# A change to a kernel

A Trainium2 kernel in raw Bass. Each change is traced through the code before it is run; then its result is given, and at the end why.

## The inputs

From the reference program:

~~~python
kernel_name = 'mk_decoder_postln_d1_seqx_r4_0bc2cd'
~~~

The reference program's inputs, by name, type and shape:

~~~text
x: float32 [32, 112, 256]
ctx_1024: float32 [32, 375, 256]
mask_BxS2_bf1: bool [32, 375]
L0_attn_W_in: float32 [256, 256]
L0_attn_Kx: float32 [128, 1, 3]
L0_attn_Kz: float32 [128, 1, 3]
L0_attn_W_xproj: float32 [32, 128]
L0_attn_W_dt: float32 [128, 16]
L0_attn_b_dt: float32 [128]
L0_attn_A_log: float32 [128, 8]
L0_attn_D: float32 [128]
L0_attn_W_out: float32 [256, 256]
L0_xattn_Wq: float32 [256, 1024]
L0_xattn_Wk: float32 [256, 1024]
L0_xattn_Wv: float32 [256, 1024]
L0_xattn_Wo: float32 [1024, 256]
L0_xattn_inv_temp: float32 [16]
L0_ffn_Wr: float32 [256, 8]
L0_ffn_br: float32 [8]
L0_ffn_W1: float32 [8, 256, 1024]
L0_ffn_b1: float32 [8, 1024]
L0_ffn_W2: float32 [8, 1024, 256]
L0_ffn_b2: float32 [8, 256]
~~~

## The kernel

This version passes the check below. Parts that the changes do not touch are left out, as marked.

~~~python
from contextlib import ExitStack
import concourse.bass as bass
from concourse import mybir
F32 = mybir.dt.float32
BF16 = mybir.dt.bfloat16
I32 = mybir.dt.int32
U8 = mybir.dt.uint8
ALU = mybir.AluOpType
ACT = mybir.ActivationFunctionType
AX_X = mybir.AxisListType.X
B, T, C = 32, 112, 256
S2 = 375
KC = C // 128
INNER, NSTATE, RANK, TAPS = 128, 8, 16, 3
# ... lines 15 to 20 stand in the diff
SC, NSC = 125, 3
TOPK = 32
E = 8
N = B * T
HID = 1024
HM = HID // 128
CAP = N * 2 // E
NT = CAP // 128
HALF = CAP // 2
CX = C + 2
TB = -(-KC * NT // 4)
NOWHERE = 1 << 20
SEL_STEP, VAL_STEP, COUNT_STEP = 14, 15, 19
GONE = -3e38
LN_EPS = 1e-5
CLIP_LO, CLIP_HI = 1e-4, 1.0
SOFTPLUS_CAP = 10.0
def wait_apart(eng, met, *waits):
    waits = [(sem, value if isinstance(value, int) else eng.to_reg(value)) for sem, value in waits]
    eng.wait_ge(met, 1)
    for sem, value in waits:
        eng.wait_ge(sem, value)
def decoder_kernel(nc, out, ins):
    ctx = ExitStack()
    with ctx:
        def sb(name, shape, dt=F32):
            return ctx.enter_context(nc.sbuf_tensor(name, shape, dt))
        xres = sb("xres", [T, B + 1, CX])
        ident_sb = sb("ident_sb", [128, 128])
        logits = sb("logits", [T, B, E])
# ... lines 51 to 62 stand in the diff
            return ctx.enter_context(nc.sbuf_tensor("m_" + name, shape, dt))
        def ps(name, shape, dt=F32):
            return ctx.enter_context(nc.psum_tensor("m_" + name, shape, dt))
        def sem(name):
# ... lines 67 to 92 stand in the diff
        mv = sb("mv", [T, GB, 2])
        veps = sb("veps", [T, GB])
# ... lines 95 to 309 stand in the diff
        def sb(name, shape, dt=F32):
            return ctx.enter_context(nc.sbuf_tensor("x_" + name, shape, dt))
        def ps(name, shape, dt=F32):
            return ctx.enter_context(nc.psum_tensor("x_" + name, shape, dt))
        def sem(name):
            return ctx.enter_context(nc.semaphore("x_" + name))
        wq = sb("wq", [128, KC, INNERX])
        wk = sb("wk", [128, KC, INNERX])
        wv = sb("wv", [128, KC, INNERX])
        wo = sb("wo", [128, PAIRS, C])
        wr = sb("wr", [128, KC, E])
        br_sb = sb("br_sb", [T, E])
# ... lines 322 to 326 left out
        xT = sb("xT_att", [128, KC, T])
# ... lines 328 to 342 left out
        summed = sb("summed_att", [T, C])
        stats = sb("stats_att", [T, 6])
        mv = sb("mv_att", [T, 2])
        veps = sb("veps_att", [T, 1])
        rstd = sb("rstd_att", [T, 1])
# ... lines 348 to 353 left out
        o_ps = ps("o_ps", [T, 2, 512])
        w_ps = ps("w_ps", [128, 2, 512])
        loaded = sem("att_loaded")
# ... lines 357 to 359 left out
        half_done = sem("att_half_done")
# ... lines 361 to 364 left out
        nmax_done, exp_done, kept_done, p_done = sem("nmax_done"), sem("exp_done"), sem("kept_done"), sem("p_done")
# ... lines 366 to 368 left out
        sum_done, stats_done, mv_done = sem("sum_done"), sem("stats_done_att"), sem("mv_done_att")
        veps_done, rstd_done, x2_done = sem("veps_done_att"), sem("rstd_done_att"), sem("x2_done")
        x2T_done, x2T_copied = sem("x2T_done"), sem("x2T_copied")
        stage_done, x2_kept = sem("stage_done"), sem("x2_kept")
        lg_done, lg_copied = sem("lg_done"), sem("lg_copied")
        LOADS = 16 * 9
        scale = float(DH) ** -0.5
        def run(eng, batch, lead_in, lead_out):
            lead_in((0, 0, 0))
            batch((0, 0, 0), (1, 0, 1), False, True)
            with eng.Fori(0, B // 2 - 1) as i:
                batch((2 * i + 1, i, 1), (2 * i + 2, i + 1, 0), True, True)
                batch((2 * i + 2, i + 1, 0), (2 * i + 3, i + 1, 1), True, True)
            batch((B - 1, B // 2 - 1, 1), (B, B // 2, 0), True, False)
            lead_out((B - 1, B // 2 - 1, 1))
        block = ctx.enter_context(nc.Block())
        @block.sync
        def _(sp):
            sp.dma_start(mask_u8[:], mask).then_inc(loaded, 16)
            sp.dma_start(wq[:], Wq.rearrange("(k p) e -> p k e", p=128)).then_inc(loaded, 16)
            sp.dma_start(temp[:], inv_temp.rearrange("(a h) -> a h", a=1).to_broadcast([128, H])).then_inc(loaded, 16)
            sp.dma_start(wk[:], Wk.rearrange("(k p) e -> p k e", p=128)).then_inc(loaded, 16)
            sp.dma_start(pick[:], mask_pick).then_inc(loaded, 16)
            sp.dma_start(wv[:], Wv.rearrange("(k p) e -> p k e", p=128)).then_inc(loaded, 16)
            sp.dma_start(wo[:], Wo.rearrange("(k p) e -> p k e", p=128)).then_inc(loaded, 16)
            sp.dma_start(wr[:], Wr.rearrange("(k p) e -> p k e", p=128)).then_inc(loaded, 16)
            sp.dma_start(br_sb[:], br.rearrange("(a h) -> a h", a=1).to_broadcast([T, E])).then_inc(loaded, 16)
            src = ctxT.rearrange("b (k p) s -> b p k s", p=128)
            for b in range(2):
                sp.dma_start(ctx_sb[b][:], src[b]).then_inc(ctx_loaded[b], 16)
            with sp.Fori(0, B // 2 - 1) as i:
                for p in range(2):
                    sp.wait_ge(loaded, LOADS)
                    sp.wait_ge(v_done, (2 * i + p) * PAIRS + PAIRS)
                    sp.dma_start(ctx_sb[p][:], src[bass.ds(2 * i + p + 2, 1)].rearrange("b p k s -> p (b k) s")).then_inc(
                        ctx_loaded[p], 16)
# ... lines 405 to 574 left out
        def _(act):
# ... lines 576 to 594 left out
            def prob_copy(b, p, hh):
                n, _, _ = b
# ... lines 597 to 601 left out
            def score_copy(b, p, hh):
                n, _, _ = b
# ... lines 604 to 608 left out
            def exps(b, p, hh):
                n, _, _ = b
                h = 2 * p + hh
                act.wait_ge(nmax_done, n * H + h + 1)
                if not (isinstance(n, int) and n == 0 and h < 4):
                    act.wait_ge(pT_done, n * H + (h - 3))
                act.activation(prob[:, h % 4, :], s_sb[:, h % 4, :], ACT.Exp, bias=nmax[:, h % 4:h % 4 + 1], scale=scale,
                               accum_out=full_sum[:, h:h + 1]).then_inc(exp_done, 1)
            def out_copy(b, half):
                n, _, _ = b
                act.wait_ge(oT_done, n * 2 + half + 1)
                if not (isinstance(n, int) and n == 0):
                    act.wait_ge(wo_done, n)
                act.activation(oT[:, 4 * half:4 * half + 4, :].rearrange("p q t -> p (q t)"), w_ps[:, 1, 0:4 * T],
                               ACT.Copy).then_inc(oT_copied, 1)
# ... lines 624 to 630 stand in the diff
            def lead_in(b):
                x_copy(0)
                for p in range(PAIRS):
                    keys_queries(b, p)
                    if p > 1:
                        values(b, p - 2)
                x_copy(1)
                score_copy(b, 0, 0)
# ... lines 639 to 691 left out
            def norm(n):
                pool.wait_ge(veps_done, n + 1)
                pool.tensor_tensor(rstd[:], veps[:], neghalf[:], ALU.pow).then_inc(rstd_done, 1)
# ... lines 695 to 744 left out
        def _(dve):
            def half_out(b, half, part):
                n, _, _ = b
# ... lines 748 to 764 left out
            def residual(b, part):
                n, _, _ = b
                xr = xres[:, bass.ds(n, 1), 0:C].rearrange("p b c -> p (b c)")
                if part == 0:
                    dve.wait_ge(wo_done, n + 1)
                    dve.tensor_tensor(summed[:], w_ps[0:T, 1, 0:C], xr, ALU.add).then_inc(sum_done, 1)
                if part == 1:
                    dve.wait_ge(sum_done, n + 1)
                    dve.bn_stats(stats[:], summed[:]).then_inc(stats_done, 1)
                if part == 2:
                    dve.wait_ge(wq_done, 1)
                    dve.wait_ge(stats_done, n + 1)
                    dve.bn_aggr(mv[:], stats[:]).then_inc(mv_done, 1)
                if part == 3:
                    dve.wait_ge(mv_done, n + 1)
# ... lines 780 to 787 stand in the diff
                dve.wait_ge(lg_done, n + 1)
                dve.tensor_tensor(logits[:, bass.ds(n, 1), :].rearrange("p b e -> p (b e)"), w_ps[0:T, 1, 0:E], br_sb[:],
                                  ALU.add).then_inc(lg_copied, 1)
            def before(b):
                return (b[0] - 1, None, None)
            def lead_in(b):
                dve.memset(v[:, :, :, DH:DH + 1], 1.0)
                dve.memset(mask_bias[:], 0.0).then_inc(masked, 1)
                dve.wait_ge(masked, 1)
                dve.wait_ge(loaded, LOADS)
                dve.tensor_scalar(mask_bias[0:B, :], mask_u8[:], 1.0, 1e30, ALU.subtract, ALU.mult).then_inc(masked, 1)
                for k in range(KC):
                    w = wq[:, k, :].rearrange("p (h d) -> p h d", h=H)
                    last = dve.tensor_tensor(w, w, temp[:].unsqueeze(2).to_broadcast([128, H, DH]), ALU.mult)
                last.then_inc(wq_done, 1)
            def batch(b, nb, has_prev, has_next):
                n = b[0]
                for j in range(PAIRS):
                    for r in range(TOPK // 8):
                        for hh in range(2):
                            h = 2 * j + hh
                            src = s_sb[:, h % 4, :] if r == 0 else work[:, hh, :]
# ... lines 810 to 842 left out
def expert_phase(nc, xres, logits, ident_sb, lower, W1, b1T, W2, b2, fin, xg, out):
    ctx = ExitStack()
    with ctx:
        def sb(name, shape, dt=F32):
            return ctx.enter_context(nc.sbuf_tensor("e_" + name, shape, dt))
        def ps(name, shape, dt=F32):
            return ctx.enter_context(nc.psum_tensor("e_" + name, shape, dt))
        def sem(name):
            return ctx.enter_context(nc.semaphore("e_" + name))
# ... lines 852 to 858 left out
        sel = sb("sel", [T, B, E], BF16)
# ... lines 860 to 878 left out
        ysum = sb("ysum_e", [128, 2, C])
        yrow = [sb(f"yrow{i}", [128, NT, C]) for i in range(2)]
        part = [sb(f"part{i}", [T, 2, GB, C]) for i in range(2)]
        stats = sb("stats_e", [T, GB, 6])
        mv = sb("mv_e", [T, GB, 2])
        veps = sb("veps_e", [T, GB])
        rstd = sb("rstd_e", [T, GB])
        neghalf = sb("neghalf_e", [T, GB])
        t_ps = ps("t_ps", [128, 2, 512])
        h_ps = ps("h_ps_e", [128, 4, 512])
        y_ps = ps("y_ps", [128, 2, 512])
# ... lines 890 to 892 left out
        exp_done = sem("gate_exp_done")
# ... lines 894 to 899 left out
        h_done, h_copied = sem("h_done_e"), sem("h_copied")
        y_done, y_added, y_scaled = sem("y_done_e"), sem("y_added"), sem("y_scaled")
# ... lines 902 to 904 left out
        stats_done, mv_done, veps_done, rstd_done = sem("stats_done_e"), sem("mv_done_e"), sem("veps_done_e"), sem("rstd_done_e")
        norm_done = sem("norm_done_e")
        o_sent = [sem(f"o_sent{i}") for i in range(2)]
        block = ctx.enter_context(nc.Block())
# ... lines 909 to 1058 left out
        def _(dve):
# ... lines 1060 to 1063 left out
            def step(ins):
                ins.then_inc(d, 1)
                n[0] += 1
                dve.wait_ge(d, n[0])
# ... lines 1068 to 1131 left out
            for g in range(GROUPS):
                pt = part[g % 2]
                xr = xres[:, g * GB:(g + 1) * GB, 0:C]
# ... lines 1135 to 1137 left out
                dve.tensor_tensor(pt[:, 0], pt[:, 0], xr, ALU.add).then_inc(add2_done, 1)
                dve.wait_ge(add2_done, g + 1)
                for b in range(GB):
                    last = dve.bn_stats(stats[:, b, :], pt[:, 0, b, :])
                last.then_inc(stats_done, 1)
                dve.wait_ge(stats_done, g + 1)
                for b in range(GB):
                    last = dve.bn_aggr(mv[:, b, :], stats[:, b, :])
                last.then_inc(mv_done, 1)
                dve.wait_ge(mv_done, g + 1)
                dve.tensor_scalar(veps[:], mv[:, :, 1], LN_EPS, None, ALU.add).then_inc(veps_done, 1)
                dve.wait_ge(rstd_done, g + 1)
# ... lines 1150 to 1175 stand in the diff
    from concourse import bacc
    from concourse.bass_utils import run_bass_kernel_spmd
    a = {k: np.asarray(v) for k, v in inputs.items()}
    tri = np.triu(np.ones((T, T)), 1)
# ... lines 1180 to 1188 stand in the diff
        "W_inT": a["L0_attn_W_in"].T,
        "Kx": a["L0_attn_Kx"],
        "Kz": a["L0_attn_Kz"],
        "W_xprojT": a["L0_attn_W_xproj"].T,
        "W_dtT": a["L0_attn_W_dt"].T,
        "b_dt": a["L0_attn_b_dt"],
        "A_log": a["L0_attn_A_log"],
        "D": a["L0_attn_D"],
        "W_outT": a["L0_attn_W_out"].T,
        "ctxT": a["ctx_1024"].transpose(0, 2, 1),
        "mask": a["mask_BxS2_bf1"].view(np.uint8),
# ... lines 1200 to 1216 left out
    feeds, ins = {}, {}
    for name, value in arrays.items():
        value = np.ascontiguousarray(value)
        feeds[f"in_{name}"] = value
        ins[name] = nc.dram_tensor(f"in_{name}", value.shape, mybir.dt.from_np(value.dtype), kind="ExternalInput").ap()
# ... lines 1222 to 1225 left out
~~~

## The check

Each version is built for the chip and then run in the instruction-level simulator with its race detector on. The run must end, and the outputs must be finite and agree with the reference within bounds. A version can fail by a data race, a semaphore race, a deadlock, NaN or inf, wrong values, a read of memory that it has not written, or a refusal by the build. The simulator fills memory that was never written with NaN and refuses most reads of bytes that still belong to an earlier tile.

## Change 1, to the kernel above

~~~diff
--- before.py
+++ after.py
@@ -15,6 +15,8 @@
 GB = 4
 GROUPS = B // GB
 GT = GB * T
+DT_AT, BC_AT, BC_ROWS = 32, (0, 64, 96), 112
+BLANK_ROWS = 8
 H, DH = 16, 64
 INNERX = H * DH
 PAIRS = H // 2
@@ -51,12 +53,11 @@
         fin = nc.dram_tensor("fin", [2 * N, C], F32).ap()
         xg = nc.dram_tensor("xg", [E * CAP, CX], F32).ap()
         state_space_phase(nc, xres, ident_sb, ins["xT"], ins["x"], ins["W_inT"], ins["Kx"], ins["Kz"], ins["W_xprojT"],
-                          ins["W_dtT"], ins["b_dt"], ins["A_log"], ins["D"], ins["W_outT"], ins["rows_sel"], ins["ident"])
-        clear_phase(nc, fin, xg)
+                          ins["W_dtT"], ins["b_dt"], ins["A_log"], ins["D"], ins["W_outT"], ins["rows_sel"], ins["ident"], fin, xg)
         attention_phase(nc, xres, logits, ident_sb, ins["ctxT"], ins["mask"], ins["mask_pick"], ins["Wq"], ins["Wk"], ins["Wv"],
                         ins["Wo"], ins["inv_temp"], ins["Wr"], ins["br"])
         expert_phase(nc, xres, logits, ident_sb, ins["lower"], ins["W1"], ins["b1T"], ins["W2"], ins["b2"], fin, xg, out)
-def state_space_phase(nc, xres, ident_sb, xT, x, W_inT, Kx, Kz, W_xprojT, W_dtT, b_dt, A_log, D, W_outT, rows_sel, ident):
+def state_space_phase(nc, xres, ident_sb, xT, x, W_inT, Kx, Kz, W_xprojT, W_dtT, b_dt, A_log, D, W_outT, rows_sel, ident, fin, xg):
     ctx = ExitStack()
     with ctx:
         def sb(name, shape, dt=F32):
@@ -67,26 +68,30 @@
             return ctx.enter_context(nc.semaphore("m_" + name))
         w_in = sb("w_in", [128, KC, 2 * INNER])
         w_xp = sb("w_xp", [INNER, RANK + 2 * NSTATE])
-        w_dt = sb("w_dt", [RANK, INNER])
+        w_rep = sb("w_rep", [INNER, BC_ROWS])
+        w_dt = sb("w_dt", [DT_AT + RANK, INNER])
         w_out = sb("w_out", [INNER, 2, C])
         taps = sb("taps", [INNER, 2, TAPS])
         bdt = sb("bdt", [INNER, 1])
         skip = sb("skip", [INNER, 1])
+        dskip = sb("dskip", [INNER, INNER])
         alog = sb("alog", [INNER, NSTATE])
         aneg = sb("aneg", [INNER, NSTATE])
-        atmp = sb("atmp", [INNER, 3, NSTATE])
-        sel = sb("sel", [2 * NSTATE, 2 * NSTATE, 128])
-        bc_sign = sb("bc_sign", [2 * NSTATE, 1])
-        xt = sb("xt", [128, KC, GT])
+        atmp = sb("atmp", [INNER, 2, NSTATE])
+        sel = sb("sel", [BC_ROWS, 2 * NSTATE, 128], BF16)
+        bc_sign = sb("bc_sign", [BC_ROWS, 1])
+        blank = sb("blank", [128, BLANK_ROWS, CX])
+        xt = [sb(f"xt{i}", [128, KC, GT]) for i in range(2)]
         pad = sb("pad", [INNER, 2, GB, T + 2])
         conv = sb("conv", [INNER, 2, GT])
-        xz = sb("xz", [INNER, 2, GT])
-        dt_sb = sb("dt_sb", [RANK, GT])
-        bc_sb = sb("bc_sb", [2 * NSTATE, GT])
+        xz = [sb(f"xz{i}", [INNER, 2, GT]) for i in range(2)]
+        dt_sb = sb("dt_sb", [DT_AT + RANK, GT])
+        bc = sb("bc", [BC_ROWS, GT])
+        bc_rest = sb("bc_rest", [BC_ROWS, GT])
+        bc_parts = [sb(f"bc_parts{i}", [BC_ROWS, GT], BF16) for i in range(2)]
         dl = sb("dl", [INNER, 4, GT])
-        decay = sb("decay", [INNER, NSTATE, GT])
+        decay = [sb(f"decay{i}", [INNER, NSTATE, GT]) for i in range(2)]
         drive = sb("drive", [INNER, NSTATE, GT])
-        ysum = sb("ysum", [INNER, GT])
         y = sb("y", [INNER, GT])
         stats = sb("stats", [T, GB, 6])
         summed = sb("summed", [T, GB, C])
@@ -95,215 +100,381 @@
         rstd = sb("rstd", [T, GB])
         neghalf = sb("neghalf", [T, GB])
         h_ps = ps("h_ps", [128, 2, 512])
-        p_ps = ps("p_ps", [128, 2, 512])
-        row_ps = ps("row_ps", [128, 4, 512])
+        p_ps = ps("p_ps", [128, 512])
+        row_ps = ps("row_ps", [128, 2, 512])
+        y_ps = ps("y_ps", [128, 512])
+        o_ps = ps("o_ps", [T, 2, 512])
         loaded = sem("weights_loaded")
-        x_loaded = sem("x_loaded")
-        ready = sem("setup_ready")
-        a_step = sem("a_step")
-        half_done = sem("half_done")
-        h_done = sem("h_done")
-        pad_done = sem("pad_done")
-        taps_done = sem("taps_done")
-        conv_done = sem("conv_done")
-        xz_done = sem("xz_done")
-        proj_done = sem("proj_done")
-        dtbc_done = sem("dtbc_done")
-        draw_done = sem("draw_done")
-        dcap_done = sem("dcap_done")
-        exp_done = sem("exp_done")
-        log_done = sem("log_done")
-        um_done = sem("um_done")
-        dfix_done = sem("dfix_done")
-        dsum_done = sem("dsum_done")
-        delta_done = sem("delta_done")
-        decay_done = sem("decay_done")
-        row_done = sem("row_done")
-        row_used = sem("row_used")
-        clip_done = sem("clip_done")
-        drive_done = sem("drive_done")
-        starts_done = sem("starts_done")
-        scan_done = sem("scan_done")
-        reduce_done = sem("reduce_done")
-        y_done = sem("y_done")
-        out_done = sem("out_done")
-        res_done = sem("res_done")
-        stats_done = sem("stats_done")
-        mv_done = sem("mv_done")
-        veps_done = sem("veps_done")
-        rstd_done = sem("rstd_done")
-        norm_done = sem("norm_done")
-        LOADS = 14
+        x_loaded = [sem(f"x_loaded{i}") for i in range(2)]
+        ready, a_step, half_done, set_done = sem("setup_ready"), sem("a_step"), sem("half_done"), sem("set_done")
+        blank_done, cleared = sem("blank_done"), sem("cleared")
+        h_done, pad_done, taps_done, conv_done = sem("h_done"), sem("pad_done"), sem("taps_done"), sem("conv_done")
+        xz_done, proj_done, bc_done, dt_done = sem("xz_done"), sem("proj_done"), sem("bc_done"), sem("dt_done")
+        part_done, rest_done, split_done = sem("part_done"), sem("rest_done"), sem("split_done")
+        draw_done, dcap_done, exp_done, log_done = sem("draw_done"), sem("dcap_done"), sem("exp_done"), sem("log_done")
+        um_done, dfix_done, dsum_done, delta_done = sem("um_done"), sem("dfix_done"), sem("dsum_done"), sem("delta_done")
+        decay_done, row_done, row_used = sem("decay_done"), sem("row_done"), sem("row_used")
+        clip_done, drive_done, starts_done, scan_done = sem("clip_done"), sem("drive_done"), sem("starts_done"), sem("scan_done")
+        ysum_done, y_done, out_done, res_done = sem("ysum_done"), sem("y_done"), sem("out_done"), sem("res_done")
+        stats_done, mv_done, veps_done = sem("stats_done"), sem("mv_done"), sem("veps_done")
+        rstd_done, norm_done = sem("rstd_done"), sem("norm_done")
+        LOADS = 16 * 11
+        NR = 2 * NSTATE
+        def run(eng, project, step, finish):
+            project((0, 0, 0))
+            step((0, 0, 0), (1, 0, 1))
+            with eng.Fori(0, GROUPS // 2 - 1) as i:
+                step((2 * i + 1, i, 1), (2 * i + 2, i + 1, 0))
+                step((2 * i + 2, i + 1, 0), (2 * i + 3, i + 1, 1))
+            step((GROUPS - 1, GROUPS // 2 - 1, 1), None)
+            finish((GROUPS - 1, GROUPS // 2 - 1, 1))
+        def is_first(k, below=1):
+            return isinstance(k, int) and k < below
         block = ctx.enter_context(nc.Block())
         @block.sync
         def _(sp):
+            def load(k, q):
+                xt_src = xT.rearrange("(k p) n -> p k n", p=128)
+                x_src = x.rearrange("b t c -> t b c")
+                if isinstance(k, int):
+                    sp.dma_start(xt[q][:], xt_src[:, :, k * GT:(k + 1) * GT]).then_inc(x_loaded[q], 16)
+                    sp.dma_start(xres[:, k * GB:(k + 1) * GB, 0:C], x_src[:, k * GB:(k + 1) * GB, :]).then_inc(x_loaded[q], 16)
+                else:
+                    sp.dma_start(xt[q][:], xt_src[:, :, bass.ds(k * GT, GT)]).then_inc(x_loaded[q], 16)
+                    sp.dma_start(xres[:, bass.ds(k * GB, GB), 0:C], x_src[:, bass.ds(k * GB, GB), :]).then_inc(x_loaded[q], 16)
             sp.dma_start(w_in[:], W_inT.rearrange("(k p) e -> p k e", p=128)).then_inc(loaded, 16)
-            sp.dma_start(w_xp[:], W_xprojT).then_inc(loaded, 16)
-            sp.dma_start(w_dt[:], W_dtT).then_inc(loaded, 16)
-            sp.dma_start(w_out[:], W_outT.rearrange("(k p) e -> p k e", p=128)).then_inc(loaded, 16)
+            load(0, 0)
             sp.dma_start(taps[:, 0, :], Kx.rearrange("c a k -> c (a k)")).then_inc(loaded, 16)
             sp.dma_start(taps[:, 1, :], Kz.rearrange("c a k -> c (a k)")).then_inc(loaded, 16)
+            sp.dma_start(w_xp[:], W_xprojT).then_inc(loaded, 16)
+            sp.dma_start(w_dt[DT_AT:DT_AT + RANK, :], W_dtT).then_inc(loaded, 16)
             sp.dma_start(bdt[:], b_dt.rearrange("(c a) -> c a", a=1)).then_inc(loaded, 16)
             sp.dma_start(skip[:], D.rearrange("(c a) -> c a", a=1)).then_inc(loaded, 16)
             sp.dma_start(alog[:], A_log).then_inc(loaded, 16)
+            sp.dma_start(ident_sb[:], ident).then_inc(loaded, 16)
             sp.dma_start(sel[:], rows_sel).then_inc(loaded, 16)
-            sp.dma_start(ident_sb[:], ident).then_inc(loaded, 16)
-            with sp.Fori(0, GROUPS) as g:
-                sp.wait_ge(loaded, 16 * 11)
-                sp.wait_ge(h_done, g)
-                sp.wait_ge(x_loaded, 32 * g)
-                sp.dma_start(xt[:], xT.rearrange("(k p) n -> p k n", p=128)[:, :, bass.ds(g * GT, GT)]).then_inc(x_loaded, 16)
-                sp.dma_start(xres[:, bass.ds(g * GB, GB), 0:C], x.rearrange("b t c -> t b c")[:, bass.ds(g * GB, GB), :]).then_inc(x_loaded, 16)
+            sp.dma_start(w_out[:], W_outT.rearrange("(k p) e -> p k e", p=128)).then_inc(loaded, 16)
+            load(1, 1)
+            sp.wait_ge(blank_done, 2)
+            n = 0
+            for i in range(E * CAP // (128 * BLANK_ROWS)):
+                sp.dma_start(xg.rearrange("(i p r) c -> i p r c", p=128, r=BLANK_ROWS)[i], blank[:]).then_inc(cleared, 16)
+                n += 1
+            for i in range(2 * N // (128 * BLANK_ROWS)):
+                sp.dma_start(fin.rearrange("(i p r) c -> i p r c", p=128, r=BLANK_ROWS)[i], blank[:, :, 0:C]).then_inc(cleared, 16)
+                n += 1
+            with sp.Fori(0, GROUPS // 2 - 1) as i:
+                for q in range(2):
+                    sp.wait_ge(loaded, LOADS)
+                    sp.wait_ge(h_done, 2 * i + q + 1)
+                    load(2 * i + q + 2, q)
+            sp.wait_ge(cleared, 16 * n)
         @block.tensor
         def _(pe):
-            pe.wait_ge(loaded, 16 * 11)
-            with pe.Fori(0, GROUPS) as g:
-                pe.wait_ge(x_loaded, 32 * (g + 1))
-                pe.wait_ge(dcap_done, g)
+            def h_product(k, half_k, q):
+                pe.wait_ge(x_loaded[q], 32 * (half_k + 1))
+                if not is_first(k):
+                    pe.wait_ge(pad_done, 2 * k)
+                    pe.wait_ge(dcap_done, k)
                 for half in range(2):
-                    for k in range(KC):
-                        mm = pe.matmul(h_ps[:, half, 0:GT], w_in[:, k, half * INNER:(half + 1) * INNER], xt[:, k, :],
-                                       start=(k == 0), stop=(k == KC - 1))
+                    for c in range(KC):
+                        mm = pe.matmul(h_ps[:, half, 0:GT], w_in[:, c, half * INNER:(half + 1) * INNER], xt[q][:, c, :],
+                                       start=(c == 0), stop=(c == KC - 1))
                 mm.then_inc(h_done, 1)
-                pe.wait_ge(xz_done, g + 1)
-                pe.wait_ge(res_done, g)
-                pe.matmul(p_ps[0:RANK, 0, 0:GT], w_xp[:, 0:RANK], xz[:, 0, :], start=True, stop=True)
-                pe.matmul(p_ps[0:2 * NSTATE, 1, 0:GT], w_xp[:, RANK:], xz[:, 0, :], start=True, stop=True).then_inc(proj_done, 1)
-                pe.wait_ge(dtbc_done, g + 1)
-                pe.matmul(h_ps[:, 0, 0:GT], w_dt[:], dt_sb[:], start=True, stop=True).then_inc(draw_done, 1)
-                for r in range(2 * NSTATE):
-                    n = g * (2 * NSTATE) + (r - 4)
-                    if r >= 4:
-                        pe.wait_ge(row_used, n + 1)
-                    else:
-                        pe.wait_ge(row_used, g * (2 * NSTATE))
-                    pe.matmul(row_ps[:, r % 4, 0:GT], sel[:, r, :], bc_sb[:], start=True, stop=True).then_inc(row_done, 1)
-                pe.wait_ge(y_done, g + 1)
+            def low_rank(k, q):
+                pe.wait_ge(xz_done, 2 * k + 1)
+                if not is_first(k):
+                    pe.wait_ge(dt_done, k)
+                pe.matmul(p_ps[0:BC_ROWS, 0:GT], w_rep[:], xz[q][:, 0, :], start=True, stop=True).then_inc(proj_done, 1)
+            def raw_delta(k):
+                pe.wait_ge(dt_done, k + 1)
+                pe.matmul(h_ps[:, 0, 0:GT], w_dt[DT_AT:DT_AT + RANK, :], dt_sb[DT_AT:DT_AT + RANK, :],
+                          start=True, stop=True).then_inc(draw_done, 1)
+            def row(k, q, r):
+                if not (is_first(k) and r < 2):
+                    pe.wait_ge(row_used, k * NR + (r - 1))
+                pe.matmul(row_ps[:, r % 2, 0:GT], sel[:, r, :], bc_parts[q][:], start=True, stop=True).then_inc(row_done, 1)
+            def out_product(k, q):
+                pe.wait_ge(y_done, k + 1)
+                if not is_first(k):
+                    pe.wait_ge(res_done, k)
                 for b in range(GB):
                     at = slice((b % 2) * C, (b % 2 + 1) * C)
-                    pe.matmul(p_ps[0:T, b // 2, at], y[:, b * T:(b + 1) * T], w_out[:, 0, :], start=True, stop=False)
-                    mm = pe.matmul(p_ps[0:T, b // 2, at], xz[:, 1, b * T:(b + 1) * T], w_out[:, 1, :], start=False, stop=True)
+                    pe.matmul(o_ps[:, b // 2, at], y[:, b * T:(b + 1) * T], w_out[:, 0, :], start=True, stop=False)
+                    mm = pe.matmul(o_ps[:, b // 2, at], xz[q][:, 1, b * T:(b + 1) * T], w_out[:, 1, :], start=False, stop=True)
                 mm.then_inc(out_done, 1)
+            def project(a):
+                k, half_k, q = a
+                pe.wait_ge(loaded, LOADS)
+                h_product(k, half_k, q)
+                pe.wait_ge(ready, 1)
+                low_rank(k, q)
+                raw_delta(k)
+            def step(a, nx):
+                k, _, q = a
+                pe.wait_ge(split_done, k + 1)
+                row(k, q, 0)
+                row(k, q, 1)
+                if nx:
+                    h_product(*nx)
+                for r in range(2, NSTATE):
+                    row(k, q, r)
+                if not is_first(k):
+                    out_product(k - 1, 1 - q)
+                row(k, q, NSTATE)
+                row(k, q, NSTATE + 1)
+                if nx:
+                    low_rank(nx[0], nx[2])
+                    raw_delta(nx[0])
+                if not is_first(k):
+                    pe.wait_ge(y_done, k)
+                pe.matmul(y_ps[:, 0:GT], dskip[:], xz[q][:, 0, :], start=True, stop=False)
+                for s in range(NSTATE):
+                    pe.wait_ge(row_used, k * NR + NSTATE + s + 1)
+                    mm = pe.matmul(y_ps[:, 0:GT], ident_sb[:], drive[:, s, :], start=False, stop=(s == NSTATE - 1))
+                    if s + 2 < NSTATE:
+                        row(k, q, NSTATE + s + 2)
+                mm.then_inc(ysum_done, 1)
+            def finish(a):
+                out_product(a[0], a[2])
+            run(pe, project, step, finish)
         @block.scalar
         def _(act):
-            act.wait_ge(loaded, 16 * 11)
-            act.activation(atmp[:, 0, :], alog[:], ACT.Abs).then_inc(a_step, 1)
-            act.wait_ge(a_step, 1)
-            act.activation(atmp[:, 0, :], atmp[:, 0, :], ACT.Exp, scale=-1.0).then_inc(a_step, 1)
-            act.wait_ge(a_step, 2)
-            act.activation(atmp[:, 0, :], atmp[:, 0, :], ACT.Ln, bias=1.0).then_inc(a_step, 1)
-            act.wait_ge(ready, 1)
-            with act.Fori(0, GROUPS) as g:
-                act.wait_ge(h_done, g + 1)
-                act.wait_ge(conv_done, 2 * g)
+            def pad_copy(k):
+                act.wait_ge(h_done, k + 1)
+                if not is_first(k):
+                    act.wait_ge(conv_done, 2 * k)
                 for half in range(2):
                     act.activation(pad[:, half, :, 1:T + 1], h_ps[:, half, 0:GT].rearrange("p (b t) -> p b t", b=GB),
                                    ACT.Copy).then_inc(pad_done, 1)
-                act.wait_ge(out_done, g)
+            def silu(k, q):
+                if not is_first(k, 2):
+                    act.wait_ge(out_done, k - 1)
                 for half in range(2):
-                    act.wait_ge(conv_done, 2 * g + half + 1)
-                    act.activation(xz[:, half, :], conv[:, half, :], ACT.Silu).then_inc(xz_done, 1) if half else \
-                        act.activation(xz[:, half, :], conv[:, half, :], ACT.Silu)
-                act.wait_ge(proj_done, g + 1)
-                act.activation(bc_sb[:], p_ps[0:2 * NSTATE, 1, 0:GT], ACT.Tanh, scale=bc_sign[:, 0:1])
-                act.activation(dt_sb[:], p_ps[0:RANK, 0, 0:GT], ACT.Copy).then_inc(dtbc_done, 1)
-                act.wait_ge(dcap_done, g + 1)
+                    act.wait_ge(conv_done, 2 * k + half + 1)
+                    act.activation(xz[q][:, half, :], conv[:, half, :], ACT.Silu).then_inc(xz_done, 1)
+            def low_rank(k):
+                act.wait_ge(proj_done, k + 1)
+                if not is_first(k):
+                    act.wait_ge(split_done, k)
+                act.activation(bc[:], p_ps[0:BC_ROWS, 0:GT], ACT.Tanh, scale=bc_sign[:, 0:1]).then_inc(bc_done, 1)
+                act.activation(dt_sb[DT_AT:DT_AT + RANK, :], p_ps[DT_AT:DT_AT + RANK, 0:GT], ACT.Copy).then_inc(dt_done, 1)
+            def soft(k):
+                act.wait_ge(dcap_done, k + 1)
                 act.activation(dl[:, 1, :], dl[:, 0, :], ACT.Exp).then_inc(exp_done, 1)
-                act.wait_ge(exp_done, g + 1)
+                act.wait_ge(exp_done, k + 1)
                 act.activation(dl[:, 2, :], dl[:, 1, :], ACT.Ln, bias=1.0).then_inc(log_done, 1)
-                act.wait_ge(delta_done, g + 1)
+            def decays(k, q):
+                act.wait_ge(delta_done, k + 1)
+                if not is_first(k, 2):
+                    act.wait_ge(scan_done, k - 1)
                 for s in range(NSTATE):
-                    last = act.activation(decay[:, s, :], dl[:, 0, :], ACT.Exp, scale=aneg[:, s:s + 1])
+                    last = act.activation(decay[q][:, s, :], dl[:, 0, :], ACT.Exp, scale=aneg[:, s:s + 1])
                 last.then_inc(decay_done, 1)
+            def y_copy(k):
+                act.wait_ge(ysum_done, k + 1)
+                if not is_first(k):
+                    act.wait_ge(out_done, k)
+                act.activation(y[:], y_ps[:, 0:GT], ACT.Copy).then_inc(y_done, 1)
+            def project(a):
+                k, _, q = a
+                act.wait_ge(loaded, LOADS)
+                act.activation(atmp[:, 0, :], alog[:], ACT.Abs).then_inc(a_step, 1)
+                act.wait_ge(a_step, 1)
+                act.activation(atmp[:, 0, :], atmp[:, 0, :], ACT.Exp, scale=-1.0).then_inc(a_step, 1)
+                act.wait_ge(a_step, 2)
+                act.activation(atmp[:, 0, :], atmp[:, 0, :], ACT.Ln, bias=1.0).then_inc(a_step, 1)
+                act.wait_ge(set_done, 1)
+                pad_copy(k)
+                silu(k, q)
+                act.wait_ge(ready, 1)
+                low_rank(k)
+                soft(k)
+                decays(k, q)
+            def step(a, nx):
+                k, _, q = a
+                if not is_first(k):
+                    y_copy(k - 1)
+                if nx:
+                    pad_copy(nx[0])
+                    silu(nx[0], nx[2])
+                    low_rank(nx[0])
+                    soft(nx[0])
+                    decays(nx[0], nx[2])
+            def finish(a):
+                y_copy(a[0])
+            run(act, project, step, finish)
         @block.gpsimd
         def _(pool):
             pool.memset(neghalf[:], -0.5).then_inc(half_done, 1)
             pool.wait_ge(half_done, 1)
-            with pool.Fori(0, GROUPS) as g:
-                pool.wait_ge(veps_done, g + 1)
+            def split(k, q):
+                mid, low = BC_AT[1], BC_AT[2]
+                pool.wait_ge(bc_done, k + 1)
+                if not is_first(k, 2):
+                    pool.wait_ge(row_done, (k - 1) * NR)
+                pool.tensor_copy(bc_parts[q][:], bc[:]).then_inc(part_done, 1)
+                pool.wait_ge(part_done, 2 * k + 1)
+                pool.tensor_tensor(bc_rest[mid:, :], bc[mid:, :], bc_parts[q][mid:, :], ALU.subtract).then_inc(rest_done, 1)
+                pool.wait_ge(rest_done, 2 * k + 1)
+                pool.tensor_copy(bc_parts[q][mid:, :], bc_rest[mid:, :]).then_inc(part_done, 1)
+                pool.wait_ge(part_done, 2 * k + 2)
+                pool.tensor_tensor(bc_rest[low:, :], bc_rest[low:, :], bc_parts[q][low:, :], ALU.subtract).then_inc(rest_done, 1)
+                pool.wait_ge(rest_done, 2 * k + 2)
+                pool.tensor_copy(bc_parts[q][low:, :], bc_rest[low:, :]).then_inc(split_done, 1)
+            def power(k):
+                pool.wait_ge(veps_done, k + 1)
                 pool.tensor_tensor(rstd[:], veps[:], neghalf[:], ALU.pow).then_inc(rstd_done, 1)
+            def project(a):
+                split(a[0], a[2])
+            def step(a, nx):
+                if not is_first(a[0]):
+                    power(a[0] - 1)
+                if nx:
+                    split(nx[0], nx[2])
+            def finish(a):
+                power(a[0])
+            run(pool, project, step, finish)
         @block.vector
         def _(dve):
-            dve.memset(pad[:], 0.0)
-            dve.memset(xres[:, B, :], 0.0)
-            dve.memset(bc_sign[:], 1.0).then_inc(starts_done, 1)
-            dve.wait_ge(starts_done, 1)
-            dve.memset(bc_sign[0:NSTATE, :], -1.0)
-            dve.wait_ge(a_step, 3)
-            dve.wait_ge(loaded, 16 * 11)
-            dve.scalar_tensor_tensor(atmp[:, 1, :], alog[:], 0.0, atmp[:, 0, :], ALU.max, ALU.add).then_inc(starts_done, 1)
-            dve.wait_ge(starts_done, 2)
-            dve.tensor_scalar(aneg[:], atmp[:, 1, :], 1e-4, -1.0, ALU.add, ALU.mult).then_inc(ready, 1)
-            with dve.Fori(0, GROUPS) as g:
+            def convolve(k):
                 for tap in range(TAPS):
                     for half in range(2):
                         src = pad[:, half, :, tap:tap + T]
                         dst = conv[:, half, :].rearrange("p (b t) -> p b t", b=GB)
-                        k = taps[:, half, tap:tap + 1]
+                        w = taps[:, half, tap:tap + 1]
                         if tap == 0:
-                            dve.wait_ge(pad_done, 2 * g + half + 1)
-                            dve.tensor_scalar(dst, src, k, None, ALU.mult).then_inc(taps_done, 1)
+                            dve.wait_ge(pad_done, 2 * k + half + 1)
+                            if not is_first(k):
+                                dve.wait_ge(xz_done, 2 * k + (half - 1))
+                            dve.tensor_scalar(dst, src, w, None, ALU.mult).then_inc(taps_done, 1)
                         else:
-                            dve.wait_ge(taps_done, g * 4 + (tap - 1) * 2 + half + 1)
-                            dve.scalar_tensor_tensor(dst, src, k, dst, ALU.mult, ALU.add).then_inc(
+                            dve.wait_ge(taps_done, k * 4 + (tap - 1) * 2 + half + 1)
+                            dve.scalar_tensor_tensor(dst, src, w, dst, ALU.mult, ALU.add).then_inc(
                                 taps_done if tap == 1 else conv_done, 1)
-                dve.wait_ge(draw_done, g + 1)
-                dve.wait_ge(decay_done, g)
-                dve.tensor_scalar(dl[:, 0, :], h_ps[:, 0, 0:GT], bdt[:, 0:1], SOFTPLUS_CAP, ALU.add, ALU.min).then_inc(dcap_done, 1)
-                dve.wait_ge(exp_done, g + 1)
-                dve.tensor_scalar(dl[:, 3, :], dl[:, 1, :], 1.0, -1.0, ALU.add, ALU.add).then_inc(um_done, 1)
-                dve.wait_ge(um_done, g + 1)
-                dve.tensor_tensor(dl[:, 3, :], dl[:, 1, :], dl[:, 3, :], ALU.subtract).then_inc(dfix_done, 1)
-                dve.wait_ge(dfix_done, g + 1)
-                dve.wait_ge(log_done, g + 1)
-                dve.tensor_tensor(dl[:, 3, :], dl[:, 2, :], dl[:, 3, :], ALU.add).then_inc(dsum_done, 1)
-                dve.wait_ge(dsum_done, g + 1)
-                dve.tensor_scalar(dl[:, 0, :], dl[:, 3, :], CLIP_LO, CLIP_HI, ALU.max, ALU.min).then_inc(delta_done, 1)
+            def delta(k, part):
+                if part == 0:
+                    dve.wait_ge(draw_done, k + 1)
+                    if not is_first(k):
+                        dve.wait_ge(decay_done, k)
+                    dve.tensor_scalar(dl[:, 0, :], h_ps[:, 0, 0:GT], bdt[:, 0:1], SOFTPLUS_CAP, ALU.add, ALU.min).then_inc(dcap_done, 1)
+                if part == 1:
+                    dve.wait_ge(exp_done, k + 1)
+                    dve.tensor_scalar(dl[:, 3, :], dl[:, 1, :], 1.0, -1.0, ALU.add, ALU.add).then_inc(um_done, 1)
+                if part == 2:
+                    dve.wait_ge(um_done, k + 1)
+                    dve.tensor_tensor(dl[:, 3, :], dl[:, 1, :], dl[:, 3, :], ALU.subtract).then_inc(dfix_done, 1)
+                if part == 3:
+                    dve.wait_ge(dfix_done, k + 1)
+                    dve.wait_ge(log_done, k + 1)
+                    dve.tensor_tensor(dl[:, 3, :], dl[:, 2, :], dl[:, 3, :], ALU.add).then_inc(dsum_done, 1)
+                if part == 4:
+                    dve.wait_ge(dsum_done, k + 1)
+                    dve.tensor_scalar(dl[:, 0, :], dl[:, 3, :], CLIP_LO, CLIP_HI, ALU.max, ALU.min).then_inc(delta_done, 1)
+            def norm(k, part):
+                if part == 0:
+                    dve.wait_ge(out_done, k + 1)
+                    for h in range(2):
+                        if isinstance(k, int):
+                            xr = xres[:, k * GB + 2 * h:k * GB + 2 * h + 2, 0:C]
+                        else:
+                            xr = xres[:, bass.ds(k * GB + 2 * h, 2), 0:C]
+                        last = dve.tensor_tensor(summed[:, 2 * h:2 * h + 2, :], o_ps[:, h, :].rearrange("p (b c) -> p b c", b=2),
+                                                 xr, ALU.add)
+                    last.then_inc(res_done, 1)
+                if part == 1:
+                    dve.wait_ge(res_done, k + 1)
+                    for b in range(GB):
+                        last = dve.bn_stats(stats[:, b, :], summed[:, b, :])
+                    last.then_inc(stats_done, 1)
+                if part == 2:
+                    wait_apart(dve, ready, (stats_done, k + 1))
+                    for b in range(GB):
+                        last = dve.bn_aggr(mv[:, b, :], stats[:, b, :])
+                    last.then_inc(mv_done, 1)
+                if part == 3:
+                    dve.wait_ge(mv_done, k + 1)
+                    dve.tensor_scalar(veps[:], mv[:, :, 1], LN_EPS, None, ALU.add).then_inc(veps_done, 1)
+                if part == 4:
+                    dve.wait_ge(rstd_done, k + 1)
+                    for b in range(GB):
+                        if isinstance(k, int):
+                            xr = xres[:, k * GB + b, 0:C]
+                        else:
+                            xr = xres[:, bass.ds(k * GB + b, 1), 0:C].rearrange("p b c -> p (b c)")
+                        last = dve.tensor_scalar(xr, summed[:, b, :], mv[:, b, 0:1], rstd[:, b:b + 1], ALU.subtract, ALU.mult)
+                    last.then_inc(norm_done, 1)
+            def project(a):
+                k, _, q = a
+                dve.memset(pad[:], 0.0).then_inc(set_done, 1)
+                dve.memset(blank[:], 0.0).then_inc(blank_done, 1)
+                dve.memset(xres[:, B, :], 0.0)
+                dve.memset(w_rep[:], 0.0)
+                dve.memset(bc_sign[:], 1.0).then_inc(set_done, 1)
+                dve.wait_ge(blank_done, 1)
+                dve.memset(blank[:, :, C + 1:CX].bitcast(I32), NOWHERE).then_inc(blank_done, 1)
+                dve.wait_ge(set_done, 2)
+                dve.wait_ge(loaded, LOADS)
+                for at in BC_AT:
+                    dve.memset(bc_sign[at:at + NSTATE, :], -1.0)
+                    dve.tensor_copy(w_rep[:, at:at + NR], w_xp[:, RANK:])
+                dve.tensor_copy(w_rep[:, DT_AT:DT_AT + RANK], w_xp[:, 0:RANK])
+                dve.tensor_scalar(dskip[:], ident_sb[:], skip[:, 0:1], None, ALU.mult)
+                dve.wait_ge(a_step, 3)
+                dve.scalar_tensor_tensor(atmp[:, 1, :], alog[:], 0.0, atmp[:, 0, :], ALU.max, ALU.add).then_inc(set_done, 1)
+                dve.wait_ge(set_done, 3)
+                dve.tensor_scalar(aneg[:], atmp[:, 1, :], 1e-4, -1.0, ALU.add, ALU.mult).then_inc(ready, 1)
+                convolve(k)
+                for part in range(5):
+                    delta(k, part)
+            def step(a, nx):
+                k, _, q = a
+                dve.wait_ge(decay_done, k + 1)
+                dve.tensor_scalar(decay[q][:], decay[q][:], CLIP_LO, CLIP_HI, ALU.max, ALU.min).then_inc(clip_done, 1)
                 for s in range(NSTATE):
-                    dve.wait_ge(row_done, g * (2 * NSTATE) + s + 1)
-                    dve.tensor_tensor(drive[:, s, :], row_ps[:, s % 4, 0:GT], xz[:, 0, :], ALU.mult).then_inc(row_used, 1)
-                dve.wait_ge(decay_done, g + 1)
-                dve.tensor_scalar(decay[:], decay[:], CLIP_LO, CLIP_HI, ALU.max, ALU.min).then_inc(clip_done, 1)
-                dve.wait_ge(clip_done, g + 1)
-                dve.wait_ge(row_used, g * (2 * NSTATE) + NSTATE)
-                dve.scalar_tensor_tensor(drive[:], decay[:], 1.0, drive[:], ALU.subtract, ALU.mult).then_inc(drive_done, 1)
-                dve.wait_ge(drive_done, g + 1)
-                dve.memset(decay[:].rearrange("p s (b t) -> p s b t", b=GB)[:, :, :, 0:1], 0.0).then_inc(starts_done, 1)
-                dve.wait_ge(starts_done, g + 3)
-                dve.tensor_tensor_scan(drive[:].rearrange("p s t -> p (s t)"), decay[:].rearrange("p s t -> p (s t)"),
+                    dve.wait_ge(row_done, k * NR + s + 1)
+                    if s == 0 and not is_first(k):
+                        dve.wait_ge(ysum_done, k)
+                    dve.tensor_tensor(drive[:, s, :], row_ps[:, s % 2, 0:GT], xz[q][:, 0, :], ALU.mult).then_inc(row_used, 1)
+                if nx:
+                    convolve(nx[0])
+                if not is_first(k):
+                    norm(k - 1, 0)
+                dve.wait_ge(clip_done, k + 1)
+                dve.wait_ge(row_used, k * NR + NSTATE)
+                dve.scalar_tensor_tensor(drive[:], decay[q][:], 1.0, drive[:], ALU.subtract, ALU.mult).then_inc(drive_done, 1)
+                if not is_first(k):
+                    norm(k - 1, 1)
+                dve.wait_ge(drive_done, k + 1)
+                dve.memset(decay[q][:].rearrange("p s (b t) -> p s b t", b=GB)[:, :, :, 0:1], 0.0).then_inc(starts_done, 1)
+                if not is_first(k):
+                    norm(k - 1, 2)
+                if nx:
+                    delta(nx[0], 0)
+                dve.wait_ge(starts_done, k + 1)
+                dve.tensor_tensor_scan(drive[:].rearrange("p s t -> p (s t)"), decay[q][:].rearrange("p s t -> p (s t)"),
                                        drive[:].rearrange("p s t -> p (s t)"), 0.0, ALU.mult, ALU.add).then_inc(scan_done, 1)
-                dve.wait_ge(scan_done, g + 1)
+                if not is_first(k):
+                    norm(k - 1, 3)
+                if nx:
+                    delta(nx[0], 1)
+                    delta(nx[0], 2)
                 for s in range(NSTATE):
-                    dve.wait_ge(row_done, g * (2 * NSTATE) + NSTATE + s + 1)
-                    dve.tensor_tensor(drive[:, s, :], row_ps[:, s % 4, 0:GT], drive[:, s, :], ALU.mult).then_inc(row_used, 1)
-                dve.wait_ge(row_used, (g + 1) * (2 * NSTATE))
-                dve.tensor_reduce(ysum[:], drive[:].rearrange("p s t -> p t s"), AX_X, ALU.add).then_inc(reduce_done, 1)
-                dve.wait_ge(reduce_done, g + 1)
-                dve.scalar_tensor_tensor(y[:], xz[:, 0, :], skip[:, 0:1], ysum[:], ALU.mult, ALU.add).then_inc(y_done, 1)
-                dve.wait_ge(out_done, g + 1)
-                dve.wait_ge(x_loaded, 32 * (g + 1))
-                for h in range(2):
-                    xr = xres[:, bass.ds(g * GB + 2 * h, 2), 0:C]
-                    last = dve.tensor_tensor(summed[:, 2 * h:2 * h + 2, :], p_ps[0:T, h, :].rearrange("p (b c) -> p b c", b=2),
-                                             xr, ALU.add)
-                last.then_inc(res_done, 1)
-                dve.wait_ge(res_done, g + 1)
-                for b in range(GB):
-                    last = dve.bn_stats(stats[:, b, :], summed[:, b, :])
-                last.then_inc(stats_done, 1)
-                dve.wait_ge(ready, 1)
-                dve.wait_ge(stats_done, g + 1)
-                for b in range(GB):
-                    last = dve.bn_aggr(mv[:, b, :], stats[:, b, :])
-                last.then_inc(mv_done, 1)
-                dve.wait_ge(mv_done, g + 1)
-                dve.tensor_scalar(veps[:], mv[:, :, 1], LN_EPS, None, ALU.add).then_inc(veps_done, 1)
-                dve.wait_ge(rstd_done, g + 1)
-                for b in range(GB):
-                    xr = xres[:, bass.ds(g * GB + b, 1), 0:C].rearrange("p b c -> p (b c)")
-                    last = dve.tensor_scalar(xr, summed[:, b, :], mv[:, b, 0:1], rstd[:, b:b + 1], ALU.subtract, ALU.mult)
-                last.then_inc(norm_done, 1)
-            dve.wait_ge(norm_done, GROUPS)
+                    dve.wait_ge(row_done, k * NR + NSTATE + s + 1)
+                    if s == 0:
+                        dve.wait_ge(scan_done, k + 1)
+                    dve.tensor_tensor(drive[:, s, :], row_ps[:, s % 2, 0:GT], drive[:, s, :], ALU.mult).then_inc(row_used, 1)
+                    if s == 2 and nx:
+                        delta(nx[0], 3)
+                    if s == 3 and nx:
+                        delta(nx[0], 4)
+                if not is_first(k):
+                    norm(k - 1, 4)
+            def finish(a):
+                for part in range(5):
+                    norm(a[0], part)
+                dve.wait_ge(norm_done, GROUPS)
+            run(dve, project, step, finish)
 def attention_phase(nc, xres, logits, ident_sb, ctxT, mask, mask_pick, Wq, Wk, Wv, Wo, inv_temp, Wr, br):
     ctx = ExitStack()
     with ctx:
@@ -624,7 +795,6 @@
             def x2_copy(b):
                 n, _, _ = b
                 act.wait_ge(x2T_done, n + 1)
-                act.wait_ge(lg_done, n)
                 act.activation(x2T[:].rearrange("p k t -> p (k t)"), w_ps[:, 1, 0:KC * T], ACT.Copy).then_inc(x2T_copied, 1)
             def before(b):
                 return (b[0] - 1, None, None)
@@ -780,8 +950,6 @@
                     dve.tensor_scalar(veps[:], mv[:, 1:2], LN_EPS, None, ALU.add).then_inc(veps_done, 1)
                 if part == 4:
                     dve.wait_ge(rstd_done, n + 1)
-                    dve.wait_ge(x2T_done, n)
-                    dve.wait_ge(x2_kept, n)
                     dve.tensor_scalar(x2[:], summed[:], mv[:, 0:1], rstd[:, 0:1], ALU.subtract, ALU.mult).then_inc(x2_done, 1)
             def logit_copy(b):
                 n, _, _ = b
@@ -1150,26 +1318,6 @@
                 for b in range(GB):
                     last = dve.tensor_scalar(pt[:, 0, b, :], pt[:, 0, b, :], mv[:, b, 0:1], rstd[:, b:b + 1], ALU.subtract, ALU.mult)
                 last.then_inc(norm_done, 1)
-def clear_phase(nc, fin, xg):
-    R = 8
-    with nc.sbuf_tensor("blank", [128, R, CX], F32) as blank, nc.semaphore("blank_done") as blank_done, \
-            nc.semaphore("cleared") as cleared, nc.Block() as block:
-        @block.vector
-        def _(dve):
-            dve.memset(blank[:], 0.0).then_inc(blank_done, 1)
-            dve.wait_ge(blank_done, 1)
-            dve.memset(blank[:, :, C + 1:CX].bitcast(I32), NOWHERE).then_inc(blank_done, 1)
-        @block.sync
-        def _(sp):
-            sp.wait_ge(blank_done, 2)
-            n = 0
-            for i in range(E * CAP // (128 * R)):
-                sp.dma_start(xg.rearrange("(i p r) c -> i p r c", p=128, r=R)[i], blank[:]).then_inc(cleared, 16)
-                n += 1
-            for i in range(2 * N // (128 * R)):
-                sp.dma_start(fin.rearrange("(i p r) c -> i p r c", p=128, r=R)[i], blank[:, :, 0:C]).then_inc(cleared, 16)
-                n += 1
-            sp.wait_ge(cleared, 16 * n)
 def kernel(**inputs):
     import ml_dtypes
     import numpy as np
@@ -1180,9 +1328,10 @@
     pick_rows = np.zeros((128, B, T), ml_dtypes.bfloat16)
     for b in range(B):
         pick_rows[b, b] = 1
-    spread = np.zeros((2 * NSTATE, 2 * NSTATE, 128), np.float32)
-    for r in range(2 * NSTATE):
-        spread[r, r] = 1
+    spread = np.zeros((BC_ROWS, 2 * NSTATE, 128), ml_dtypes.bfloat16)
+    for at in BC_AT:
+        for r in range(2 * NSTATE):
+            spread[at + r, r] = 1
     arrays = {
         "x": a["x"],
         "xT": a["x"].reshape(N, C).T,
~~~

### Trace

1. The hunks in order.
- Constants: `DT_AT = 32`, `BC_AT = (0, 64, 96)`, `BC_ROWS = 112`, `BLANK_ROWS = 8`.
- The `clear_phase` call goes; `fin` and `xg` pass into `state_space_phase`.
- Buffers: new `w_rep`, `dskip`, `blank`, `bc`, `bc_rest`, bf16 `bc_parts`; `xt`, `xz`, `decay` doubled; `sel` becomes bf16 with 112 rows.
- PSUM: `h_ps` 2, `p_ps` 1, `row_ps` 2, `y_ps` 1, `o_ps` 2 banks. All five engine programs become `project`/`step`/`finish`; `x_loaded` splits in two.
- `x2_copy` loses `lg_done`.
- `residual` part 4 loses `x2T_done` and `x2_kept`.
- `clear_phase` is deleted.
- Host `spread` gets ones at rows 0, 64, 96 plus r.

2. Space and load counts. PSUM is 2+1+2+1+2 = 8 banks. SBUF per partition: `xres` 33·258·4 = 34056, `decay` 28672, `drive` 14336, `blank` 8256, `xt`, `xz`, `dl` 7168 each; the whole stays near 140 KiB. `loaded` has 11 DMAs, matching `LOADS` = 176. `x_loaded[q]` gains 32 per load; group 7 waits 32·4 = 128 on slot 1 (groups 1, 3, 5, 7). The reload of `xt[q]` for group k+2 waits `h_done >= k+1`, the end of its readers.

3. Partition ranges. `bc_rest[64:]` spans 64..111 and `[96:]` spans 96..111; both inputs of each subtract start together. `raw_delta` has `w_dt` and `dt_sb` both at partition 32 with 16 rows, the rows that the DMA and the ACT copy write. `bc_rest[96:]` is written by the first subtract before the second reads it (`part_done` 2k+2 follows `rest_done` 2k+1). Rows 0-15, 64-79, 96-111 hold high, middle and low parts, and `sel` sums exactly those; rows 32-47 hold a finite tanh times zero.

4. Setup ordering on DVE. `memset(w_rep)` and `memset(bc_sign, 1.0)` precede `wait_ge(set_done, 2)`, and the overwrites follow it. `w_rep`, `dskip`, `bc_sign` are read after `ready`, raised by the later `aneg` instruction on the FIFO queue. `pad_copy(0)` follows `set_done >= 1`, the `pad` memset. The blank DMAs follow `blank_done >= 2`.

5. `h_ps` bank 0. Does `raw_delta(k)` overwrite what `pad_copy(k)` reads? It waits `dt_done` k+1, raised by an ACT instruction after `pad_copy(k)`. `h_product(k)` waits `pad_done >= 2k` (bank 1) and `dcap_done >= k` (bank 0 read by `delta(k-1, 0)`). Both close.

6. `xz`. `xz_done` now gains 2 per group. PE `low_rank(k)` waits 2k+1, half 0. Half 1 is read in `out_product(k)`, after `y_done` k+1; `y_copy(k)` stands after `silu(k)` on ACT. DVE reads `xz[q][:, 0]` after `row_done`, which follows `split_done`, `bc_done`, and so `silu(k)`. `silu(k)` waits `out_done >= k-1`; `out_product(k-2)` follows `ysum(k-2)`, which waited `row_used` up to (k-2)·16+16.

7. `conv`. At tap 0, `convolve(k)` waits `xz_done >= 2k + half - 1`. Is that enough? `silu(k-1)` half 0 raises the count to 2k-1 and half 1 to 2k; for k=1 the waits are 1 and 2. The counts match exactly.

8. Rows. Global row n = 16k+r waits `row_used >= n-1`, so row n-2 of the same bank has been read; rows 0 and 1 of group 0 skip it. In the second half, `mm` s waits 16k+9+s, the write of `drive[:, s]`; row 10+s needs the same count. DVE s=0 waits `ysum_done >= k` before rewriting `drive`. `bc_parts[q]` is rewritten after `row_done >= (k-1)·16`, all rows of k-2: for k=2, 16.

9. `dl` and `decay`. `delta(k, 0)` waits `decay_done >= k`, the reads of `dl[:, 0]` by `decays(k-1)`. `soft(k)` rewrites `dl[:, 1]` and `dl[:, 2]` after `dcap_done` k+1, which follows parts 1-3 of k-1 on DVE. `delta(k, 4)` rewrites `dl[:, 0]` after `log_done`. `decays(k)` waits `scan_done >= k-1`, the last read of that slot. `bc` waits `split_done >= k`.

10. `y_ps`, `y`, `o_ps`. The first `y_ps` matmul has `start=True` and waits `y_done >= k`; the interleaved `row` matmuls clear other banks only. `y_copy(k)` waits `out_done >= k`. `out_product(k)` waits `res_done >= k`; its groups close before the next `start=True` in a bank. `norm(k, 0)` has no `x_loaded` wait, but PE waited for both DMAs of that load before `out_done` could rise.

11. Deadlock, step 1 by hand. DVE clips (`decay_done` 2, from ACT step 0). PE: rows 16, 17, then `h_product(2)` needs `pad_done` 4 and `dcap_done` 2, both from step 0. ACT: `y_copy(0)`, `pad_copy(2)`. DVE uses rows 16-23 and convolves group 2. PE `out_product(0)` raises `out_done` 1, freeing `silu(2)` and `norm(0, 0)`. PE rows 24, 25, `low_rank(2)`, `raw_delta(2)`; ACT `low_rank(2)` needs `split_done` 2, from Pool step 0. Pool step 1 blocks in `power(0)` until `norm(0, 3)`, after the scan; nothing before the scan needs `split(2)`. `delta(2, 0)` gets `draw_done` 3. `delta(2, 3)` needs `log_done`, which ACT gives without PE. Step 0: `pe.wait_ge(split_done, 1)` is met by Pool `project`. The last step and `finish` reach `norm_done` 8. No cycle appears.

12. Norm buffers. `norm(k, 0)` rewrites `summed`, read by `norm(k-1, 4)` at the end of the previous step; many DVE instructions and waits on later DVE increments (`taps_done`) lie between, except in `finish`, where `norm(7, 0)` directly follows `norm(6, 4)`. Its wait `out_done` 8 derives from `row_used` 128, raised before `norm(6, 4)`. This is a write after a read on one FIFO engine; the Trainium skill page "VectorE: DVE Perf Modes" warns of read-after-write only and does not say more. `rstd` is rewritten by `power(7)` after `veps_done` 8, later than `norm(6, 4)`.

13. Cleared DRAM. SP ends on `cleared >= 16·n`, n = 7+7; `xg` and `fin` are next touched in later phases.

14. Attention waits removed. `x2_copy(n)` writes `x2T`, read by the logits matmul of n-1; part 4 writes `x2`, read by the transpose and the keep-copy of n-1. On PE the visible chain is plausible: `x2T_done` n+1 and `wo_done` n+1 share bank `w_ps[:, 1]` with the logits of n-1. The reader behind `x2_kept` and the PE order are in lines left out, so whether an indirect chain covers `x2_kept` cannot be settled from the printed lines.

15. Registers. Loop waits use more expressions per engine than before; `wait_apart` existed unused-by-diff in the passing version, and the builder's limit is not stated.

16. Weighing. No printed line gives a certain fault. The riskiest new access is the tap-0 write of `conv`, closed by `dve.wait_ge(xz_done, 2 * k + (half - 1))`. Possible risks, in order: a race on `x2` from the dropped `x2_kept` wait, the same-engine reuse of `summed` in `finish`, a build refusal. The forecast is a pass, with moderate confidence.

Verdict before the run: it passes the check (chance of passing: 57 in 100).

### Result

The version failed with a data race.

~~~text
RaceCondition: Single-core race (core 0)
WRITE(m_summed) without proper synchronization with prior op READ(m_summed) which is DVE instruction #366, but this WRITE is only synchronized with DVE instructions through #365.
Prior Instruction I-1308 : DVE TensorScalarPtr wait:S[m_rstd_done]>=7 out=[dt.float32@xres_set+6192:[[8514, 112], [1, 256]]] in=[dt.float32@m_summed_set:[[1024, 112], [1, 256]], dt.float32@m_mv_set:[[8, 112], [1, 1]], dt.float32@m_rstd_set:[[4, 112], [1, 1]]] op0=AluOpType.subtract reverse0=False op1=AluOpType.mult reverse1=False apply_transpose=False is_tensor_scalar_addr=False is_scalar_tensor_tensor=False is_tensor_tensor_scan=False negate_second_output=False 
Current Instruction I-1313 : DVE TensorTensor wait:S[m_out_done]>=8 out=[dt.float32@m_summed_set:[[1024, 112], [1, 512]]] in=[dt.float32@m_o_ps_set:[[1024, 112], [1, 512]], dt.float32@xres_set+7224:[[8514, 112], [258, 2], [1, 256]]] op=AluOpType.add 
~~~

## Trying a fix

Step 12 found this pair and let it stand as a write after a read on one queue. Here I-1308 is `norm(6, 4)` with b = 0 (`m_rstd_done` 7, `xres` offset 6192 = 24·258), DVE #366; I-1313 is `norm(7, 0)`, ordered through #365 only, since `m_out_done` 8 does not follow #366.

~~~diff
--- before.py
+++ after.py
@@ -472,4 +472,5 @@
                     norm(k - 1, 4)
             def finish(a):
+                dve.wait_ge(norm_done, GROUPS - 1)
                 for part in range(5):
                     norm(a[0], part)
~~~

`norm_done` rises once per group, on the last read of `summed`, so 7 before `norm(7, 0)` orders all four reads of group 6. All seven increments precede the wait, so it cannot deadlock, and the constant needs no loop value. Step 7 has no `convolve`, but its row 2 waits for a later `row_used`, which covers `norm(6, 0)`. The attention waits dropped on `x2` and `x2T` may still hide a race behind left-out lines. Chance of passing: 77 in 100.

The patched version passed the check.

The pass confirms the cause: with `norm_done` at 7 required before `norm(7, 0)`, the race report is gone and none shows behind it; the patched version was not run on a chip. The wait supplies the missing order, so it cures the fault. Earlier groups still rely on the indirect chain through the rows. No race showed from the dropped attention waits.

## Why change 1 failed

The rule that decides is the check's: queue order on DVE is not counted, so a rewrite with no drain between needs a semaphore chain from the earlier read or from a later DVE instruction. Inside `step` one exists: `out_product(k)` follows `row(k + 1, q, 7)`, which waits `row_used` 16(k+1)+6, raised after `norm(k - 1, 4)`. Before the change, `out_done` g+1 followed `y_done`, raised on DVE after the previous group's normalising. The Trainium skill page "VectorE: DVE Perf Modes" measures same-engine read-after-write; harm from this pair on a chip was not tested.

The trace in hindsight. Step 12 reached the pair and its chain, then let it go as "a write after a read on one FIFO engine", taking queue order for enough. The passing code guards the same kind of hazard: `dve.wait_ge(drive_done, g + 1)` stands between a DVE read of `decay` and the DVE `memset` of it. `norm_done` was raised by the reads yet waited on only at the end of `finish`. Step 16 ranked this below `x2_kept` and forecast a pass.

Step 12 also errs with "(`taps_done`) lie between, except in `finish`": step 7 has no `convolve`; `norm(6, 0)` is covered by `out_done` 7, through `row_used` 118. Its "does not say more" is wrong too: that page also describes the DRAIN after each DVE op and says that it is no data-visibility fence. Step 15's "unused-by-diff" is false: `norm` part 2 calls `wait_apart`. Step 1's "All five engine programs become `project`/`step`/`finish`" is false as well: SP keeps its own `load` and `Fori`, and only PE, ACT, Pool and DVE call `run`. The `x2_kept`, `x2T_done` and `lg_done` waits of step 14 stay dropped in the patched version, which passed; that settles them for the simulator only.

To carry over. When a raw Bass loop is software-pipelined, check the epilogue separately: follow the waits at or before a buffer's first rewrite back to the latest same-engine instruction that they cover. If that stands before the last read of the old data and no drain stands between that read and the rewrite, this check's race detector reports a race even on one compute engine's queue.
